# A change to a kernel

A Trainium2 kernel in raw Bass. Each change is traced through the code before it is run; then its result is given, and at the end why.

## The inputs

From the reference program:

~~~python
kernel_name = 'mk_adj_ffn_d1_adj_r2_10da6a'
_drawn_inputs = setup_inputs
def setup_inputs(seed: int=0):
    np.random.seed(seed)
    _w = jnp.asarray
    def _rec_inputs():
        import jax
        import jax.numpy as jnp
        _gk = jax.random.key(seed)
        x = -0.0002928 + 1 * jax.random.normal(jax.random.fold_in(_gk, 1), (128, 64, 128), jnp.float32)
        _a = jax.random.bernoulli(jax.random.fold_in(_gk, 2), 0.125, (64, 64))
        _a = jnp.logical_or(_a, jnp.swapaxes(_a, -1, -2))
        _a = jnp.logical_or(_a, jnp.eye(64, dtype=bool))
        adj = _a.astype(jnp.int32)
        return (x, adj)
    x, adj = _rec_inputs()
    def _L0_gnn_setup():
        import jax, jax.numpy as jnp
        import numpy as np
        ALPHA = 0.2
        key = jax.random.key(seed)
        k1, k2, k3, k4 = jax.random.split(key, 4)
        B, N, Din, Dout = (8, 1024, 128, 128)
        h = jax.random.normal(k1, (B, N, Din), dtype=jnp.float32)
        adj = jax.random.randint(k2, (N, N), 0, 2, dtype=jnp.int32)
        w_bound = float(np.sqrt(6.0 / (Din + Dout)))
        a_bound = float(np.sqrt(6.0 / (2 * Dout + 1)))
        W = jax.random.uniform(k3, (Din, Dout), dtype=jnp.float32, minval=-w_bound, maxval=w_bound)
        a = jax.random.uniform(k4, (2 * Dout, 1), dtype=jnp.float32, minval=-a_bound, maxval=a_bound)
        return {'h': h, 'adj': adj, 'W': W, 'a': a}
    _L0_gnn_all = _L0_gnn_setup()
    _L0_gnn_in = {k: v for k, v in _L0_gnn_all.items() if k in ('W', 'a')}
    del _L0_gnn_all
    def _L0_ffn_setup():
        import jax, jax.numpy as jnp
        import numpy as np
        B, S, D, H, E, K = (8, 4096, 128, 512, 8, 2)
        key = jax.random.key(seed)
        ks = jax.random.split(key, 7)
        s_in = 1.0 / np.sqrt(D)
        s_hid = 1.0 / np.sqrt(H)
        return {'x': jax.random.normal(ks[0], (B, S, D), dtype=jnp.float32), 'Wg': jax.random.uniform(ks[1], (E, D), jnp.float32, -s_in, s_in), 'bg': jax.random.uniform(ks[2], (E,), jnp.float32, -s_in, s_in), 'W1': jax.random.uniform(ks[3], (E, H, D), jnp.float32, -s_in, s_in), 'b1': jax.random.uniform(ks[4], (E, H), jnp.float32, -s_in, s_in), 'W2': jax.random.uniform(ks[5], (E, D, H), jnp.float32, -s_hid, s_hid), 'b2': jax.random.uniform(ks[6], (E, D), jnp.float32, -s_hid, s_hid)}
    _L0_ffn_all = _L0_ffn_setup()
    _L0_ffn_in = {k: v for k, v in _L0_ffn_all.items() if k in ('Wg', 'bg', 'W1', 'b1', 'W2', 'b2')}
    del _L0_ffn_all
    return {'x': x, 'adj': adj, 'L0_gnn_W': _L0_gnn_in['W'], 'L0_gnn_a': _L0_gnn_in['a'], 'L0_ffn_Wg': _L0_ffn_in['Wg'], 'L0_ffn_bg': _L0_ffn_in['bg'], 'L0_ffn_W1': _L0_ffn_in['W1'], 'L0_ffn_b1': _L0_ffn_in['b1'], 'L0_ffn_W2': _L0_ffn_in['W2'], 'L0_ffn_b2': _L0_ffn_in['b2']}
def setup_inputs(seed=0):
    import zlib
    import numpy as np
    out = dict(_drawn_inputs(seed))
    spreads = {}
    factors = {'L0_ffn_b1': 4.006, 'L0_ffn_b2': 3.186}
    for name, (base, spread) in spreads.items():
        noise = np.random.default_rng([zlib.crc32(name.encode()), seed]).standard_normal(out[name].shape)
        drawn = base * np.exp(spread * noise) if base else spread * noise
        out[name] = jnp.asarray(drawn.astype(out[name].dtype))
    for name, factor in factors.items():
        out[name] = (out[name] * factor).astype(out[name].dtype)
    return out
~~~

## The kernel

This version passes the check below. Parts that the changes do not touch are left out, as marked.

~~~python
import concourse.bass as bass
from concourse import mybir
from contextlib import ExitStack
F32 = mybir.dt.float32
F32R = mybir.dt.float32r
BF16 = mybir.dt.bfloat16
I32 = mybir.dt.int32
U32 = mybir.dt.uint32
ALU = mybir.AluOpType
ACT = mybir.ActivationFunctionType
AX = mybir.AxisListType.X
P = 128
NODES = 64
TOKENS = 128 * NODES
D = 128
H = 512
E = 8
SUB = 4
GROUP = SUB * P
GROUPS = TOKENS // GROUP
HC = H // P
WEIGHT, ID = D, D + 1
ROW = D + 2
CAP = TOKENS + GROUP
EPS = 1e-5
SLOPE = 0.2
AHEAD = 4
BATCHES = [slice(0, 1), slice(1, AHEAD)]
BATCH = AHEAD - 1
FULL = TOKENS // GROUP
BUFS = 4
QUADS = 7
POOL_SUMS = 4
FILL_STEP, FILL_NORM, FILL_TABLE = 3, 8, 45
EARLY_SUMS = 6
STAGES = 5
MASKED = -1e30
META = 4
FIRST = 1
HIGH, LOW = 9, 10
C_IDENT = 0
C_BEFORE = C_IDENT + P
C_EXPERT = C_BEFORE + P
C_BASE = C_EXPERT + 2 * SUB * E
C_TOKEN = C_BASE + SUB * E
C_PAD = C_TOKEN + 2 * SUB
C_FULL = C_PAD + SUB
C_END = C_FULL + FULL
def shape_constants(np):
    c = np.zeros((P, C_END), np.float32)
    c[:, C_IDENT:C_IDENT + P] = np.eye(P)
    c[:, C_BEFORE:C_BEFORE + P] = np.triu(np.ones((P, P)), 1)
    c[:, C_EXPERT:C_BASE] = np.tile(np.arange(E), 2 * SUB)
    c[:, C_BASE:C_TOKEN] = np.tile(np.arange(E) * CAP, SUB)
    for k in range(2):
        c[:, C_TOKEN + k * SUB:C_TOKEN + (k + 1) * SUB] = (np.arange(P)[:, None] * SUB + np.arange(SUB)[None, :]
                                                           + k * TOKENS - GROUP)
    c[:, C_PAD:C_FULL] = 2 * TOKENS + np.arange(P)[:, None] * SUB + np.arange(SUB)[None, :]
    c[:, C_FULL:C_END] = GROUP * (np.arange(FULL) + 1)
    return c
def gnn_moe_kernel(nc, x, adj, w, wt, a, wg_t, bg, w1_t, b1_t, w2_t, b2_t, consts, out):
    ctx = ExitStack()
    with ctx:
        def sb(name, shape, dt=F32):
            return ctx.enter_context(nc.sbuf_tensor(name, shape, dt))
        def sem(name):
            return ctx.enter_context(nc.semaphore(name))
        slots = nc.dram_tensor("expert_slots", [E * CAP, ROW], F32, kind="Internal").ap()
        moe_rows = nc.dram_tensor("moe_rows", [2 * TOKENS + GROUP, D], F32, kind="Internal").ap()
        moe_groups = moe_rows[0:2 * TOKENS, :].rearrange("(k g p s) d -> k g p (s d)", k=2, s=SUB, p=P)
        x_groups = x.rearrange("(g s p) d -> g p s d", s=SUB, p=P)
        out_groups = out.rearrange("(g s p) d -> g p s d", s=SUB, p=P)
        cst = sb("cst", [P, C_END])
        ident = cst[:, C_IDENT:C_IDENT + P]
        expert_no = cst[:, C_EXPERT:C_BASE].rearrange("p (k s e) -> p k s e", k=2, s=SUB)
        ident_b = sb("ident_b", [P, P], BF16)
# ... lines 77 to 84 left out
        wt_sb = sb("wt_sb", [P, D])
        a_sb = sb("a_sb", [P, 2])
        a_rep = sb("a_rep", [P, 2, P])
# ... lines 88 to 100 left out
        pad_rows = sb("pad_rows", [P, SUB, ROW])
# ... lines 102 to 148 left out
        count_f = sb("count_f", [P, GROUPS + 1, E])
        count_i = sb("count_i", [P, E], I32)
        blocks_f = sb("blocks_f", [P, E])
        blocks_i = sb("blocks_i", [P, E], I32)
        blocks_r = sb("blocks_r", [P, E])
        blocks_m = sb("blocks_m", [P, E])
        ones8 = sb("ones8", [P, E])
        until_f = sb("until_f", [P, E])
        until_i = sb("until_i", [P, E + 2], I32)
        late_f = sb("late_f", [P, GROUPS // 2 - 1])
        late_i = sb("late_i", [P, GROUPS // 2 - 1], I32)
        pairs_f = sb("pairs_f", [P, 1])
        short = sb("short", [P, FULL, 2, GROUPS // 2])
        due_f = sb("due_f", [P, FULL, 2])
        due_i = sb("due_i", [P, FULL, 2], I32)
        xs = sb("xs", [P, SUB, ROW])
        xh = sb("xh", [P, GROUP], F32R)
        xl = sb("xl", [P, GROUP], F32R)
        meta = sb("meta", [P, META, SUB, 2])
        hr = [v[:, :, :].rearrange("p s d -> p (s d)") for v in (z, score, prob, prob_t)]
        hh = sb("hh", [P, HC, GROUP], F32R)
        hl = sb("hl", [P, HC, GROUP], F32R)
        yb = sb("yb", [P, GROUP])
        ys = [hrelu, hexp, u, xn1]
        ysi = [sb(f"ysi{b}", [P, SUB], I32) for b in range(BUFS)]
        def moe_in(k, g):
            free = E if k == 0 else E - 1
            home = ((w1_raw, w2_raw), (w1_hi, w1_lo, w2_hi))[k][g // free][:, g % free]
            return home.bitcast(F32) if len(home.shape) == 2 else home.bitcast(F32).rearrange("p c d -> p (c d)")
        bank = [ctx.enter_context(nc.psum_tensor(f"bank{n}", [P, 512], F32)) for n in range(8)]
        ps_t1, ps_z, ps_wh, ps_tp, ps_av, ps_t3, ps_route, ps_setup = bank
        ps_gate, ps_rank, ps_count = ps_route[:, 0:SUB * E], ps_setup[:, 0:SUB * E], ps_setup[:, 64:64 + E]
        ps_h = bank[0:4]
        ps_x, ps_y, ps_yt = bank[4:7]
# ... lines 183 to 259 left out
        met = sem("met")
# ... lines 261 to 265 left out
        blocks_ok = sem("blocks_ok")
        late_ok = sem("late_ok")
        landed = sem("landed")
        pool_sum_ok = sem("pool_sum_ok")
        table_ok = sem("table_ok")
        pads_out = sem("pads_out")
        pad0_out = sem("pad0_out")
        xs_in = sem("xs_in")
        xs_ps = sem("xs_ps")
        xh_ok = sem("xh_ok")
        xl_ok = sem("xl_ok")
        meta_ok = sem("meta_ok")
        h_ps = sem("h_ps")
        r_ok = sem("r_ok")
# ... lines 280 to 290 left out
        due_met = sem("due_met")
        moe_got, moe_got1 = ([sem(f"{n}{g}") for g in range(GROUPS)] for n in ("moe_got", "moe_got1_"))
        x_in, rows_out = ([sem(f"{n}{q}") for q in range(2)] for n in ("x_in", "rows_out"))
        scattered = [sem(f"scattered{b}") for b in range(BUFS)]
        def tiles(ap):
            return ap[:, :].rearrange("p (t j) -> p t j", t=SUB)
        def later(n):
            return not isinstance(n, int) or n > 0
        def norms(gx):
            return 2 if not isinstance(gx, int) or gx + AHEAD < GROUPS else 1
        def by_steps(eng, step):
            def at(t):
                step(t, [t - n if 0 <= t - n < GROUPS else None for n in range(STAGES)], t % 2, t // 2)
            for t in range(LOW):
                at(t)
            with eng.Fori(LOW // 2, GROUPS // 2 - 1) as m:
                for q in range(2):
                    step(2 * m + q, [2 * m + (q - n) for n in range(STAGES)], q, m)
            for t in range(GROUPS - 2, GROUPS + STAGES - 1):
                at(t)
        def block_bound(eng, e):
            return eng.value_load(until_i[0:1, e:e + 1], min_val=1, max_val=TOKENS * 2 // GROUP + E)
        def block_bounds(eng):
            eng.wait_ge(table_ok, 1)
            return [0] + [block_bound(eng, e) for e in range(E)]
        def pairs_and_rest(eng):
            eng.wait_ge(table_ok, 1)
            return [eng.value_load(until_i[0:1, E + n:E + n + 1], min_val=1, max_val=most) for n, most in ((0, E), (1, 2))]
        def all_sent(eng, pairs, rest):
            for b in range(2):
                eng.wait_ge(scattered[b], pairs * (16 * SUB) + 16 * SUB * QUADS)
            eng.wait_ge(scattered[2], rest * (16 * SUB) + 16 * SUB * QUADS)
            eng.wait_ge(scattered[3], 16 * SUB * (QUADS + 1))
        block = ctx.enter_context(nc.Block())
        @block.sync
        def _(sp):
            sp.dma_start(a_sb[:, :], a).then_inc(c_a, 16)
            sp.dma_start(cst[:, :], consts).then_inc(c_cst, 16)
            sp.dma_start(x_all[:, 0, :, :], x_groups[0]).then_inc(x_in[0], 16)
            sp.dma_start(wt_sb[:, :], wt).then_inc(c_wt, 16)
            sp.wait_ge(int_zeros, 1)
            sp.dma_start(adj_i[0:NODES, 0:NODES], adj).then_inc(c_adj0, 16)
            sp.dma_start(adj_i[NODES:P, NODES:P], adj).then_inc(c_adj1, 16)
# ... lines 334 to 337 left out
            with sp.Fori(1, GROUPS // 2) as m:
                for q in range(2):
                    sp.wait_ge(x_in[q], 16 * m)
                    sp.dma_start(x_all[:, bass.ds(2 * m + q, 1), :, :],
                                 x_groups[bass.ds(2 * m + q, 1)].rearrange("g p s d -> p g s d")).then_inc(x_in[q], 16)
            sp.dma_start(w1_raw[:, :, :], w1_t).then_inc(c_w1, 16)
            sp.dma_start(w2_raw[:, :, :, :], w2_t).then_inc(c_w2, 16)
            sp.dma_start(b1_sb[:, :, :], b1_t).then_inc(c_b1, 16)
            sp.dma_start(b2_sb[:, :], b2_t).then_inc(c_b2, 16)
            def pass_on(m, q):
                g = 2 * m + q
                xn2_due, sent, passed = [v if isinstance(v, int) else nc.snap(v) for v in
                                         (SUB * g + SUB, 16 * 2 * SUB * m, 32 * g)]
                sp.wait_ge(xn2_ok, xn2_due)
                if later(m):
                    sp.wait_ge(rows_out[q], sent)
                if later(g):
                    sp.wait_ge(rowx_ok, passed)
                for k in range(2):
                    sp.dma_start(rows[q][:, k, :, 0:D], xn2[q][:, :, :]).then_inc(rowx_ok, 16)
# ... lines 358 to 360 left out
                for q in range(2):
                    pass_on(m, q)
            sp.wait_ge(pads_ok, 1)
            sp.wait_ge(table_ok, 1)
            n = sp.value_load(count_i[0:1, 0:1], min_val=0, max_val=TOKENS)
            sp.dma_start(slots[bass.ds(n, GROUP), :].rearrange("(p s) r -> p s r", s=SUB), pad_rows[:, :, :]).then_inc(pad0_out, 16)
            def load_block(first_row, i):
                sp.wait_ge(xs_ps, i + FIRST)
                sp.wait_ge(meta_ok, i + FIRST)
                sp.dma_start(xs[:, :, :], slots[bass.ds(first_row, GROUP), :].rearrange("(p s) r -> p s r", s=SUB)
                             ).then_inc(xs_in, 16)
            bounds = [0, block_bound(sp, 0)]
            with sp.Fori(0, bounds[1]) as i:
                own = nc.s_assert_within(i, 0, FULL - 1, skip_runtime_bounds_check_because="an expert has at most TOKENS tokens")
                for q in range(2):
                    due = sp.value_load(due_i[0:1, bass.ds(own, 1), q], min_val=16 * 2 * SUB, max_val=16 * 2 * SUB * (GROUPS // 2))
                    sp.wait_ge(rows_out[q], due)
                    sp.sem_inc(due_met, 1)
                sp.wait_ge(pad0_out, 16)
                load_block(own * GROUP, i)
            for q in range(2):
                sp.wait_ge(rows_out[q], 16 * 2 * SUB * (GROUPS // 2))
            for e in range(1, E):
                bounds.append(block_bound(sp, e))
                sp.wait_ge(pads_out, 16 * e)
                with sp.Fori(bounds[e], bounds[e + 1]) as i:
                    row = nc.s_assert_within((i - bounds[e]) * GROUP + e * CAP, e * CAP, (e + 1) * CAP - GROUP,
                                             skip_runtime_bounds_check_because="an expert has at most TOKENS tokens")
                    load_block(row, i)
            sp.wait_ge(xs_in, bounds[E] * 16)
            sp.sem_inc(xs_in, 16)
            def read_plane(k, g):
                sp.dma_start(moe_in(k, g), moe_groups[k, g]).then_inc((moe_got, moe_got1)[k][g], 16)
            sp.wait_ge(landed, bounds[E - 1])
            sp.sem_inc(due_met, 1)
            for g in range(GROUPS):
                read_plane(0, g)
            sp.wait_ge(late_ok, 4)
            for h in range(GROUPS // 2):
                due = bounds[E]
                if h < GROUPS // 2 - 1:
                    due = sp.value_load(late_i[0:1, h:h + 1], min_val=E - 1, max_val=TOKENS * 2 // GROUP + E)
                sp.wait_ge(landed, due)
                sp.sem_inc(due_met, 1)
                for g in (2 * h, 2 * h + 1):
                    read_plane(1, g)
        @block.gpsimd
        def _(pool):
            nc.gpsimd.memset(adj_i[:, :], 0).then_inc(int_zeros, 1)
            nc.gpsimd.memset(pad_rows[:, :, :], 0.0).then_inc(row_zeros, 1)
            pool.wait_ge(c_cst, 16)
            pool.wait_ge(row_zeros, 1)
            nc.gpsimd.tensor_copy(pad_rows[:, :, ID].bitcast(I32), cst[:, C_PAD:C_FULL]).then_inc(pads_ok, 1)
            def step(t, groups, q, m):
                gr = groups[4]
                if gr is not None:
                    pool.wait_ge(slot_ok, gr + 1)
                    pool.wait_ge(rowx_ok, 32 * (gr + 1))
                    pool.sem_inc(stood, 1)
                    for k in range(2):
                        for j in range(SUB):
                            nc.gpsimd.indirect_dma_start(
                                out=slots, out_offset=bass.IndirectOffsetOnAxis(
                                    ap=slot_i[q][:, k * SUB + j:k * SUB + j + 1], axis=0),
                                in_=rows[q][:, k, j, :], in_offset=None).then_inc(rows_out[q], 16)
            by_steps(pool, step)
            pairs, rest = pairs_and_rest(pool)
            def send_rows(i, b):
                pool.wait_ge(ys_ok, i + (FIRST + 2))
                pool.sem_inc(stood, 1)
                for t in range(SUB):
                    nc.gpsimd.indirect_dma_start(
                        out=moe_rows, out_offset=bass.IndirectOffsetOnAxis(ap=ysi[b][:, t:t + 1], axis=0),
                        in_=ys[b][:, t, :], in_offset=None).then_inc(scattered[b], 16)
            def land(b, sent):
                pool.wait_ge(scattered[b], sent * (16 * SUB))
                pool.sem_inc(landed, 1)
            def pool_sum(g):
                pool.wait_ge(moe_got[g], 16)
                x2 = x_all[:, g, :, :].rearrange("p s d -> p (s d)")
                nc.gpsimd.tensor_tensor(x2, x2, moe_in(0, g), ALU.add).then_inc(pool_sum_ok, 1)
            with pool.Fori(0, QUADS) as m:
                for b in range(BUFS):
                    send_rows(BUFS * m + b, b)
            for b in range(BUFS):
                pool.wait_ge(scattered[b], QUADS * (16 * SUB))
            pool.sem_inc(landed, BUFS * QUADS)
            with pool.Fori(0, pairs) as n:
                for b in range(2):
                    send_rows(2 * n + (BUFS * QUADS + b), b)
                for b in range(2):
                    land(b, n + (QUADS + 1))
            with pool.Fori(0, rest) as r:
                send_rows(2 * pairs + r + BUFS * QUADS, 2)
                land(2, r + (QUADS + 1))
            send_rows(2 * pairs + rest + BUFS * QUADS, 3)
            pool_sum(GROUPS - POOL_SUMS)
            land(3, QUADS + 1)
            for g in range(GROUPS - POOL_SUMS + 1, GROUPS):
                pool_sum(g)
        @block.scalar
        def _(act):
            nc.scalar.preload_act_table_set("natural_log_exp_and_others")
            act.wait_ge(c_cst, 16)
            nc.scalar.copy(act_scratch[:, :], cst[:, 0:1]).then_inc(yb_ok, FIRST)
            def high_halves(e):
                act.wait_ge(c_w1, 16)
                act.wait_ge(c_w2, 16)
                nc.scalar.copy(w1_hi[:, bass.ds(e, 1), :].rearrange("p e h -> p (e h)"),
                               w1_raw[:, bass.ds(e, 1), :].rearrange("p e h -> p (e h)"))
                nc.scalar.copy(w2_hi[:, bass.ds(e, 1), :, :].rearrange("p e c d -> p (e c d)"),
                               w2_raw[:, bass.ds(e, 1), :, :].rearrange("p e c d -> p (e c d)")).then_inc(hi_ok, 1)
            act.wait_ge(wa_ps, 1)
            nc.scalar.copy(w_a[:, :, :], ps_setup[:, 0:2 * P].rearrange("p (k j) -> p k j", k=2)).then_inc(wa_ok, 1)
            def first_root(b):
                n = BATCHES[b].stop - BATCHES[b].start
                act.wait_ge(var1_ok, b + 1)
                if b > 0:
                    act.wait_ge(rstd1_ok, b)
                nc.scalar.activation(log_v[:, 0:n, :], var1[:, BATCHES[b], :], ACT.Ln).then_inc(log1_ok, 1)
                act.wait_ge(log1_ok, b + 1)
                nc.scalar.activation(root[:, 0:n, :], log_v[:, 0:n, :], ACT.Exp, scale=-0.5).then_inc(root1_ok, 1)
            def step(t, groups, q, m):
# ... lines 484 to 532 left out
                if gx is not None:
# ... lines 534 to 536 left out
                    for j in range(SUB):
                        nc.scalar.activation(xn2[q][:, j, :], x_all[:, bass.ds(gx, 1), j, :].rearrange("p g d -> p (g d)"), ACT.Identity, bias=shift[:, j:j + 1],
                                             scale=rstds[:, bass.ds(gx, 1), 0, j]).then_inc(xn2_ok, 1)
                if g0 is not None:
                    act.wait_ge(wh_ps, g0 + 1)
                    nc.scalar.copy(wh[:, :, :], tiles(ps_wh)).then_inc(wh_ok, 1)
                if gx is not None:
# ... lines 544 to 546 left out
                    nc.scalar.copy(xn2_t[:, :], ps_t3[:, :]).then_inc(xn2_t_ok, 1)
                if isinstance(t, int) and t + 1 < len(BATCHES):
                    first_root(t + 1)
            by_steps(act, step)
            act.wait_ge(table_ok, 1)
            act.wait_ge(pads_ok, 1)
            act.wait_ge(c_b1, 16)
            act.wait_ge(c_b2, 16)
            def round_x(i):
                act.wait_ge(xs_ps, i + FIRST + 1)
                nc.scalar.copy(xh[:, :], ps_x[:, :]).then_inc(xh_ok, 1)
            round_x(0)
            bounds = [0]
            for e in range(E):
                bounds.append(block_bound(act, e))
                if e + 1 < E:
                    n = act.value_load(count_i[0:1, e + 1:e + 2], min_val=0, max_val=TOKENS)
                    act.dma_start(slots[bass.ds(n + (e + 1) * CAP, GROUP), :].rearrange("(p s) r -> p s r", s=SUB),
                                  pad_rows[:, :, :]).then_inc(pads_out, 16)
                with act.Fori(bounds[e], bounds[e + 1]) as i:
                    for c in range(HC):
                        act.wait_ge(h_ps, HC * i + (c + 1))
                        nc.scalar.activation(hr[c], ps_h[c][:, :], ACT.Relu, bias=b1_sb[:, e, c:c + 1]
                                             ).then_inc(r_ok, 1)
                        if c % 2:
                            nc.scalar.activation(hh[:, c, :], ps_h[c][:, :], ACT.Relu, bias=b1_sb[:, e, c:c + 1]
                                                 ).then_inc(hh_odd_ok, 1)
                    round_x(i + 1)
                    act.wait_ge(y_ps, i + 1)
                    nc.scalar.activation(yb[:, :], ps_y[:, :], ACT.Identity, bias=b2_sb[:, e:e + 1]
                                         ).then_inc(yb_ok, 1)
            for g in range(GROUPS):
                act.wait_ge(final_ok, g + 1)
                act.dma_start(out_groups[g], x_all[:, g, :, :]).then_inc(out_ok, 16)
            act.wait_ge(out_ok, 16 * GROUPS)
        @block.vector
        def _(dve):
            nc.vector.memset(ones_b[:, :], 1.0)
            nc.vector.memset(ones8[:, :], 1.0).then_inc(meta_ok, FIRST)
            nc.vector.memset(yb[:, :], 0.0).then_inc(ys_ok, FIRST + 1)
            nc.vector.memset(meta[:, :, :, :], 0.0)
            nc.vector.memset(count_f[:, 0, :], 0.0).then_inc(start_ok, 1)
            dve.wait_ge(c_cst, 16)
            nc.vector.tensor_copy(ident_b[:, :], ident)
            nc.vector.tensor_copy(before_b[:, :], cst[:, C_BEFORE:C_BEFORE + P])
            nc.vector.tensor_copy(token_f[:, :, :], cst[:, C_TOKEN:C_PAD].rearrange("p (k s) -> p k s", k=2))
# ... lines 593 to 604 left out
            def first_stats(b):
# ... lines 606 to 615 left out
                dve.wait_ge(aggr1_ok, b + 1)
                nc.vector.tensor_scalar(var1[:, BATCHES[b], :], mv1[:, BATCHES[b], :, 1], EPS, None, ALU.add).then_inc(var1_ok, 1)
            def first_rstd(b):
                n = BATCHES[b].stop - BATCHES[b].start
                dve.wait_ge(root1_ok, b + 1)
                nc.vector.tensor_tensor(square[:, 0:n, :], root[:, 0:n, :], root[:, 0:n, :], ALU.mult).then_inc(square1_ok, 1)
                dve.wait_ge(square1_ok, 2 * b + 1)
                nc.vector.scalar_tensor_tensor(square[:, 0:n, :], square[:, 0:n, :], -0.5, var1[:, BATCHES[b], :], ALU.mult, ALU.mult
                                               ).then_inc(square1_ok, 1)
                dve.wait_ge(square1_ok, 2 * b + 2)
                nc.vector.scalar_tensor_tensor(rstd1[:, BATCHES[b], :], square[:, 0:n, :], 1.5, root[:, 0:n, :], ALU.add, ALU.mult
                                               ).then_inc(rstd1_ok, 1)
            def step(t, groups, q, m):
# ... lines 629 to 631 left out
                if gr is not None:
                    dve.wait_ge(rank_ps, gr + 1)
                    dve.wait_ge(base_ok, gr + 1)
                    nc.vector.tensor_tensor(rank[:, :, :], ps_rank.rearrange("p (t e) -> p t e", t=SUB),
                                            base[:, :, :], ALU.add).then_inc(rank_ok, 1)
                    nc.vector.tensor_tensor(count_f[:, bass.ds(gr + 1, 1), :].rearrange("p g e -> p (g e)"), ps_count,
                                            count_f[:, bass.ds(gr, 1), :].rearrange("p g e -> p (g e)"), ALU.add
# ... lines 639 to 648 left out
                if gr is not None:
# ... lines 650 to 652 left out
                    with nc.allow_low_precision(reason="one term of a sum is a slot's number, the others are zero"):
                        nc.vector.tensor_reduce(slot_i[q][:, :], slot_p[:, :, :, :].rearrange("p k t e -> p (k t) e"),
                                                AX, ALU.add).then_inc(slot_ok, 1)
                if gx is not None and norms(gx) > 1:
                    dve.wait_ge(x_in[q], 16 * (m + 2))
# ... lines 658 to 668 left out
                if g1 is not None:
                    dve.wait_ge(score_ok, g1 + 1)
                    nc.vector.tensor_reduce(neg_max[:, :], score[:, :, :], AX, ALU.max, negate=True).then_inc(neg_ok, 1)
                if gx is not None:
                    dve.wait_ge(u_ok, gx + 1)
                    nc.vector.scalar_tensor_tensor(x_all[:, bass.ds(gx, 1), :, :].rearrange("p g s d -> p (g s) d"),
                                                   u[:, :, :], -1.0,
                                                   x_all[:, bass.ds(gx, 1), :, :].rearrange("p g s d -> p (g s) d"),
                                                   ALU.add, ALU.add).then_inc(x2_ok, 1)
                if gx is not None:
                    dve.wait_ge(x2_ok, gx + 1)
# ... lines 680 to 704 left out
                if gl is not None:
                    if later(gl):
                        dve.wait_ge(rowid_ok, gl)
                        dve.wait_ge(token_ok, gl)
                    nc.vector.tensor_scalar(token_f[:, :, :], token_f[:, :, :], float(GROUP), None, ALU.add).then_inc(token_ok, 1)
                if gx is not None:
                    for j in range(SUB):
# ... lines 712 to 725 left out
                if gl is not None:
# ... lines 727 to 729 left out
                    nc.vector.tensor_tensor(logit[:, :, :], ps_gate.rearrange("p (t e) -> p t e", t=SUB),
                                            bg_sb[:, None, :].to_broadcast([P, SUB, E]), ALU.add).then_inc(logit_ok, 1)
                    dve.wait_ge(logit_ok, gl + 1)
                    dve.sem_inc(met, 1)
# ... lines 734 to 736 left out
                    dve.wait_ge(top_ok, gl + 1)
                    nc.vector.tensor_tensor(gap[:, :], top[:, :, 1], top[:, :, 0], ALU.subtract).then_inc(gap_ok, 1)
                    for j in range(SUB):
                        last = nc.vector.max_index(top_i[:, j, :], top[:, j, :], logit[:, j, :])
# ... lines 741 to 761 left out
                if gx is not None:
                    dve.wait_ge(root2_ok, gx + 1)
                    n = norms(gx)
                    nc.vector.tensor_tensor(square2[:, 0:n, :], root2[:, 0:n, :], root2[:, 0:n, :], ALU.mult).then_inc(square2_ok, 1)
                if gl is not None:
                    dve.wait_ge(gape_ok, gl + 1)
                    nc.vector.tensor_scalar(gap_1[:, :], gap_e[:, :], 1.0, None, ALU.add).then_inc(gap1_ok, 1)
                if gx is not None:
                    dve.wait_ge(square2_ok, 2 * gx + 1)
                    nc.vector.scalar_tensor_tensor(square2[:, 0:n, :], square2[:, 0:n, :], -0.5, var2[:, 0:n, :], ALU.mult, ALU.mult
                                                   ).then_inc(square2_ok, 1)
                if gl is not None:
                    if later(m + (q - 2)):
                        dve.wait_ge(rows_out[1 - q], 16 * 2 * SUB * (m + (q - 2)))
                    dve.wait_ge(gap1_ok, gl + 1)
                    nc.vector.reciprocal(rows[1 - q][:, 0, :, WEIGHT], gap_1[:, :]).then_inc(p1_ok, 1)
                if gx is not None:
                    dve.wait_ge(square2_ok, 2 * gx + 2)
                    if later(gx):
                        dve.wait_ge(xn2_ok, SUB * gx)
                    nc.vector.scalar_tensor_tensor(rstds[:, bass.ds(gx, 1), 0:n, :].rearrange("p g k s -> p (g k) s"), square2[:, 0:n, :],
                                                   1.5, root2[:, 0:n, :], ALU.add, ALU.mult).then_inc(rstd2_ok, 1)
                if gl is not None:
                    dve.wait_ge(p1_ok, gl + 1)
# ... lines 786 to 792 left out
                if gl is not None:
# ... lines 794 to 797 left out
                    nc.vector.scalar_tensor_tensor(rows[1 - q][:, 1, :, ID].bitcast(I32), above[:, :], -float(TOKENS), token_f[:, 1, :],
                                                   ALU.mult, ALU.add).then_inc(rowid_ok, 1)
                if isinstance(t, int) and t + 1 < len(BATCHES):
                    first_stats(t + 1)
# ... lines 802 to 805 left out
            def low_halves(e):
                dve.wait_ge(hi_ok, e + 1)
                for lo, raw, hi in ((w1_lo[:, bass.ds(e, 1), :], w1_raw[:, bass.ds(e, 1), :], w1_hi[:, bass.ds(e, 1), :]),
                                    (w2_lo[:, bass.ds(e, 1), :, :], w2_raw[:, bass.ds(e, 1), :, :],
                                     w2_hi[:, bass.ds(e, 1), :, :])):
                    flat = "p e h -> p (e h)" if raw is not None and len(raw.shape) == 3 else "p e c d -> p (e c d)"
                    last = nc.vector.tensor_tensor(lo.rearrange(flat), raw.rearrange(flat), hi.rearrange(flat).bitcast(F32),
                                                   ALU.subtract)
                last.then_inc(lo_ok, 1)
# ... lines 815 to 819 left out
            dve.wait_ge(blocks_ok, 1)
            nc.vector.tensor_scalar(blocks_i[:, :], blocks_f[:, :], 0.5 - 0.5 / GROUP, None, ALU.subtract).then_inc(blocks_ok, 1)
            dve.wait_ge(blocks_ok, 2)
            nc.vector.tensor_copy(blocks_r[:, :], blocks_i[:, :]).then_inc(blocks_ok, 1)
            dve.wait_ge(blocks_ok, 3)
            nc.vector.tensor_scalar(blocks_m[:, :], blocks_r[:, :], 1.0, None, ALU.max).then_inc(blocks_ok, 1)
            dve.wait_ge(blocks_ok, 4)
            nc.vector.tensor_tensor_scan(until_f[:, :], ones8[:, :], blocks_m[:, :], 0.0, ALU.mult, ALU.add).then_inc(blocks_ok, 1)
            dve.wait_ge(blocks_ok, 5)
            nc.vector.tensor_copy(until_i[:, 0:E], until_f[:, :])
# ... lines 830 to 833 left out
            nc.vector.tensor_tensor(short[:, :, :, :], cst[:, C_FULL:C_END][:, :, None, None].to_broadcast([P, FULL, 2, GROUPS // 2]),
                                    count_f[:, 0:GROUPS, 0].rearrange("p (m q) -> p q m", q=2)[:, None, :, :]
                                    .to_broadcast([P, FULL, 2, GROUPS // 2]), ALU.is_gt).then_inc(blocks_ok, 1)
            dve.wait_ge(blocks_ok, 7)
            nc.vector.scalar_tensor_tensor(blocks_f[:, 0:1], pairs_f[:, :], -2.0, until_f[:, E - 1:E], ALU.mult, ALU.add
                                           ).then_inc(blocks_ok, 1)
            dve.wait_ge(blocks_ok, 8)
            nc.vector.tensor_reduce(due_f[:, :, :], short[:, :, :, :], AX, ALU.add).then_inc(blocks_ok, 1)
            dve.wait_ge(blocks_ok, 9)
            nc.vector.tensor_scalar(until_i[:, E + 1:E + 2], blocks_f[:, 0:1], float(BUFS * QUADS + 1), None, ALU.subtract)
            dve.wait_ge(blocks_ok, 10)
            nc.vector.tensor_scalar(due_i[:, :, :], due_f[:, :, :], 16.0 * 2 * SUB, 16.0 * 2 * SUB, ALU.mult, ALU.max
                                    ).then_inc(table_ok, 1)
            pairs, rest = pairs_and_rest(dve)
            def low_x(i):
                dve.wait_ge(xh_ok, i + 1)
                nc.vector.tensor_tensor(xl[:, :], ps_x[:, :], xh[:, :].bitcast(F32), ALU.subtract).then_inc(xl_ok, 1)
            def keep_meta(i):
                dve.wait_ge(xs_in, 16 * (i + 1))
                nc.vector.tensor_copy(meta[:, bass.ds(i & (META - 1), 1), :, :].rearrange("p n t k -> p (n t) k"),
                                      xs[:, :, WEIGHT:ROW]).then_inc(meta_ok, 1)
            def weigh(i, b, sent):
                kept = (i + META) & (META - 1)
                dve.wait_ge(meta_ok, i + FIRST + 1)
                dve.wait_ge(yt_ps, i + 2)
                if later(sent):
                    dve.wait_ge(scattered[b], sent * (16 * SUB))
                nc.vector.tensor_tensor(ys[b][:, :, :], tiles(ps_yt), meta[:, bass.ds(kept, 1), :, 0].rearrange("p n t -> p (n t)")
                                        [:, :, None].to_broadcast([P, SUB, D]), ALU.mult)
                nc.vector.tensor_copy(ysi[b][:, :], meta[:, bass.ds(kept, 1), :, 1].rearrange("p n t -> p (n t)").bitcast(I32)
                                      ).then_inc(ys_ok, 1)
            def halve_hidden(i):
                dve.wait_ge(ys_ok, i + FIRST)
                for c in range(HC):
                    if c % 2 == 0:
                        dve.wait_ge(r_ok, HC * i + (c + 1))
                        nc.vector.tensor_copy(hh[:, c, :], hr[c]).then_inc(hh_even_ok, 1)
                    if c == 0:
                        keep_meta(i + 1)
                    if c % 2 == 0:
                        dve.wait_ge(hh_even_ok, HC // 2 * i + (c // 2 + 1))
                    else:
                        dve.wait_ge(hh_odd_ok, HC // 2 * i + (c // 2 + 1))
                    nc.vector.tensor_tensor(hl[:, c, :], hr[c], hh[:, c, :].bitcast(F32), ALU.subtract
                                            ).then_inc(hl_ok, 1)
                low_x(i + 1)
            def turn(i, b, sent):
                halve_hidden(i + 1)
                weigh(i, b, sent)
            nc.vector.tensor_scalar(late_f[:, :], count_f[:, 2:GROUPS:2, E - 1], float(GROUP - 1), 1.0 / GROUP, ALU.add, ALU.mult
                                    ).then_inc(late_ok, 1)
            dve.wait_ge(late_ok, 1)
            nc.vector.tensor_scalar(late_i[:, :], late_f[:, :], 0.5 - 0.5 / GROUP, None, ALU.subtract).then_inc(late_ok, 1)
            dve.wait_ge(late_ok, 2)
            nc.vector.tensor_copy(late_f[:, :], late_i[:, :]).then_inc(late_ok, 1)
            dve.wait_ge(late_ok, 3)
            nc.vector.tensor_tensor(late_i[:, :], late_f[:, :], until_f[:, E - 2:E - 1].to_broadcast([P, GROUPS // 2 - 1]), ALU.add
                                    ).then_inc(late_ok, 1)
            keep_meta(0)
            low_x(0)
            halve_hidden(0)
            for b in range(BUFS):
                turn(b, b, 0)
            with dve.Fori(1, QUADS) as m:
                for b in range(BUFS):
                    turn(BUFS * m + b, b, m)
            with dve.Fori(0, pairs) as n:
# ... lines 901 to 904 left out
            def low_sum(g):
                dve.wait_ge(moe_got[g], 16)
                x2 = x_all[:, g, :, :].rearrange("p s d -> p (s d)")
                nc.vector.tensor_tensor(x2, x2, moe_in(0, g), ALU.add).then_inc(sum_ok, 1)
            for g in range(EARLY_SUMS):
                low_sum(g)
# ... lines 911 to 913 left out
            for g in range(GROUPS):
# ... lines 915 to 919 left out
                x2 = x_all[:, g, :, :].rearrange("p s d -> p (s d)")
                nc.vector.tensor_tensor(x2, x2, moe_in(1, g), ALU.add).then_inc(final_ok, 1)
        @block.tensor
        def _(pe):
            pe.wait_ge(c_cst, 16)
            pe.wait_ge(c_wt, 16)
            pe.wait_ge(a_rep_ok, 1)
            nc.tensor.matmul(ps_setup[:, 0:P], wt_sb[:, :], a_rep[:, 0, :], start=True, stop=True).then_inc(xs_ps, FIRST)
            nc.tensor.matmul(ps_setup[:, P:2 * P], wt_sb[:, :], a_rep[:, 1, :], start=True, stop=True).then_inc(wa_ps, 1)
            def fill(tile, n):
                for _ in range(n):
                    nc.tensor.matmul(tiles(tile), ident_b[:, :], mask_b[:, :, :], start=True, stop=True)
            def step(t, groups, q, m):
                g0, g1, gx, gl, _ = groups
# ... lines 934 to 997 left out
                if gx is not None:
# ... lines 999 to 1003 left out
                    for j in range(SUB):
                        last = nc.tensor.matmul(ps_gate[:, j * E:(j + 1) * E], xn2_t[:, j * P:(j + 1) * P], wg_sb[:, :],
                                                start=True, stop=True)
                    last.then_inc(gate_ps, 1)
            by_steps(pe, step)
            pe.wait_ge(table_ok, 1)
            pe.wait_ge(z_ok, GROUPS)
            fill(ps_z, FILL_TABLE)
            bounds = block_bounds(pe)
            def transpose_x(i):
                pe.wait_ge(xs_in, 16 * (i + 1))
                for t in range(SUB):
                    last = nc.tensor.transpose(ps_x[:, t * P:(t + 1) * P], xs[:, t, 0:D], ident)
                last.then_inc(xs_ps, 1)
            def transpose_y(i):
                pe.wait_ge(yb_ok, i + (FIRST + 1))
                pe.wait_ge(ys_ok, i + (1 + FIRST))
                for t in range(SUB):
                    last = nc.tensor.transpose(ps_yt[:, t * D:(t + 1) * D], yb[:, t * P:(t + 1) * P], ident)
                last.then_inc(yt_ps, 1)
            transpose_x(0)
# ... lines 1025 to 1049 left out
def kernel(x, adj, L0_gnn_W, L0_gnn_a, L0_ffn_Wg, L0_ffn_bg, L0_ffn_W1, L0_ffn_b1, L0_ffn_W2, L0_ffn_b2):
# ... lines 1051 to 1053 left out
    def laid(v):
        return np.ascontiguousarray(v)
# ... lines 1056 to 1071 left out
    aps = {n: nc.dram_tensor(n, v.shape, mybir.dt.from_np(v.dtype), kind="ExternalInput").ap() for n, v in arrays.items()}
    out = nc.dram_tensor("out", (TOKENS, D), F32, kind="ExternalOutput").ap()
# ... lines 1074 to 1077 left out
~~~

## The check

Each version is built for the chip and then run in the instruction-level simulator with its race detector on. The run must end, and the outputs must be finite and agree with the reference within bounds. A version can fail by a data race, a semaphore race, a deadlock, NaN or inf, wrong values, a read of memory that it has not written, or a refusal by the build. The simulator fills memory that was never written with NaN and refuses most reads of bytes that still belong to an earlier tile.

## Change 1, to the kernel above

~~~diff
--- before.py
+++ after.py
@@ -36,6 +36,7 @@
 STAGES = 5
 MASKED = -1e30
 META = 4
+SLOTS = 4
 FIRST = 1
 HIGH, LOW = 9, 10
 C_IDENT = 0
@@ -155,13 +156,13 @@
         ones8 = sb("ones8", [P, E])
         until_f = sb("until_f", [P, E])
         until_i = sb("until_i", [P, E + 2], I32)
-        late_f = sb("late_f", [P, GROUPS // 2 - 1])
-        late_i = sb("late_i", [P, GROUPS // 2 - 1], I32)
+        late_f = sb("late_f", [P, GROUPS // 2 - 1, 2])
+        late_i = sb("late_i", [P, GROUPS // 2 - 1, 2], I32)
         pairs_f = sb("pairs_f", [P, 1])
         short = sb("short", [P, FULL, 2, GROUPS // 2])
         due_f = sb("due_f", [P, FULL, 2])
         due_i = sb("due_i", [P, FULL, 2], I32)
-        xs = sb("xs", [P, SUB, ROW])
+        xs = sb("xs", [P, SLOTS, SUB, ROW])
         xh = sb("xh", [P, GROUP], F32R)
         xl = sb("xl", [P, GROUP], F32R)
         meta = sb("meta", [P, META, SUB, 2])
@@ -324,6 +325,7 @@
         block = ctx.enter_context(nc.Block())
         @block.sync
         def _(sp):
+            sp.sem_inc(xs_in, 16)
             sp.dma_start(a_sb[:, :], a).then_inc(c_a, 16)
             sp.dma_start(cst[:, :], consts).then_inc(c_cst, 16)
             sp.dma_start(x_all[:, 0, :, :], x_groups[0]).then_inc(x_in[0], 16)
@@ -365,10 +367,11 @@
             n = sp.value_load(count_i[0:1, 0:1], min_val=0, max_val=TOKENS)
             sp.dma_start(slots[bass.ds(n, GROUP), :].rearrange("(p s) r -> p s r", s=SUB), pad_rows[:, :, :]).then_inc(pad0_out, 16)
             def load_block(first_row, i):
-                sp.wait_ge(xs_ps, i + FIRST)
-                sp.wait_ge(meta_ok, i + FIRST)
-                sp.dma_start(xs[:, :, :], slots[bass.ds(first_row, GROUP), :].rearrange("(p s) r -> p s r", s=SUB)
-                             ).then_inc(xs_in, 16)
+                sp.wait_ge(xs_ps, i + 1)
+                sp.wait_ge(meta_ok, i + 1)
+                sp.wait_ge(xs_in, 16 * i + 16)
+                sp.dma_start(xs[:, bass.ds(i & (SLOTS - 1), 1), :, :].rearrange("p n s r -> p (n s) r"),
+                             slots[bass.ds(first_row, GROUP), :].rearrange("(p s) r -> p s r", s=SUB)).then_inc(xs_in, 16)
             bounds = [0, block_bound(sp, 0)]
             with sp.Fori(0, bounds[1]) as i:
                 own = nc.s_assert_within(i, 0, FULL - 1, skip_runtime_bounds_check_because="an expert has at most TOKENS tokens")
@@ -387,23 +390,20 @@
                     row = nc.s_assert_within((i - bounds[e]) * GROUP + e * CAP, e * CAP, (e + 1) * CAP - GROUP,
                                              skip_runtime_bounds_check_because="an expert has at most TOKENS tokens")
                     load_block(row, i)
-            sp.wait_ge(xs_in, bounds[E] * 16)
+            sp.wait_ge(xs_in, bounds[E] * 16 + 16)
             sp.sem_inc(xs_in, 16)
             def read_plane(k, g):
                 sp.dma_start(moe_in(k, g), moe_groups[k, g]).then_inc((moe_got, moe_got1)[k][g], 16)
-            sp.wait_ge(landed, bounds[E - 1])
-            sp.sem_inc(due_met, 1)
-            for g in range(GROUPS):
-                read_plane(0, g)
             sp.wait_ge(late_ok, 4)
-            for h in range(GROUPS // 2):
-                due = bounds[E]
-                if h < GROUPS // 2 - 1:
-                    due = sp.value_load(late_i[0:1, h:h + 1], min_val=E - 1, max_val=TOKENS * 2 // GROUP + E)
-                sp.wait_ge(landed, due)
-                sp.sem_inc(due_met, 1)
-                for g in (2 * h, 2 * h + 1):
-                    read_plane(1, g)
+            for k in range(2):
+                for h in range(GROUPS // 2):
+                    due = bounds[E - 1 + k]
+                    if h < GROUPS // 2 - 1:
+                        due = sp.value_load(late_i[0:1, h:h + 1, k], min_val=1, max_val=TOKENS * 2 // GROUP + E)
+                    sp.wait_ge(landed, due)
+                    sp.sem_inc(due_met, 1)
+                    for g in (2 * h, 2 * h + 1):
+                        read_plane(k, g)
         @block.gpsimd
         def _(pool):
             nc.gpsimd.memset(adj_i[:, :], 0).then_inc(int_zeros, 1)
@@ -425,16 +425,17 @@
                                 in_=rows[q][:, k, j, :], in_offset=None).then_inc(rows_out[q], 16)
             by_steps(pool, step)
             pairs, rest = pairs_and_rest(pool)
-            def send_rows(i, b):
+            def send_rows(i, b, landings=()):
                 pool.wait_ge(ys_ok, i + (FIRST + 2))
                 pool.sem_inc(stood, 1)
                 for t in range(SUB):
+                    if t == SUB // 2 and landings:
+                        for of, sent in landings:
+                            pool.wait_ge(scattered[of], sent * (16 * SUB))
+                        pool.sem_inc(landed, 1)
                     nc.gpsimd.indirect_dma_start(
                         out=moe_rows, out_offset=bass.IndirectOffsetOnAxis(ap=ysi[b][:, t:t + 1], axis=0),
                         in_=ys[b][:, t, :], in_offset=None).then_inc(scattered[b], 16)
-            def land(b, sent):
-                pool.wait_ge(scattered[b], sent * (16 * SUB))
-                pool.sem_inc(landed, 1)
             def pool_sum(g):
                 pool.wait_ge(moe_got[g], 16)
                 x2 = x_all[:, g, :, :].rearrange("p s d -> p (s d)")
@@ -442,20 +443,18 @@
             with pool.Fori(0, QUADS) as m:
                 for b in range(BUFS):
                     send_rows(BUFS * m + b, b)
-            for b in range(BUFS):
+            for b in range(BUFS - 1):
                 pool.wait_ge(scattered[b], QUADS * (16 * SUB))
-            pool.sem_inc(landed, BUFS * QUADS)
+            pool.sem_inc(landed, BUFS * QUADS - 1)
             with pool.Fori(0, pairs) as n:
-                for b in range(2):
-                    send_rows(2 * n + (BUFS * QUADS + b), b)
-                for b in range(2):
-                    land(b, n + (QUADS + 1))
+                send_rows(2 * n + BUFS * QUADS, 0, ((3, QUADS), (1, n + QUADS)))
+                send_rows(2 * n + (BUFS * QUADS + 1), 1, ((0, n + (QUADS + 1)),))
             with pool.Fori(0, rest) as r:
-                send_rows(2 * pairs + r + BUFS * QUADS, 2)
-                land(2, r + (QUADS + 1))
-            send_rows(2 * pairs + rest + BUFS * QUADS, 3)
+                send_rows(2 * pairs + r + BUFS * QUADS, 2, ((1, pairs + QUADS), (2, r + QUADS)))
+            send_rows(2 * pairs + rest + BUFS * QUADS, 3, ((2, rest + QUADS),))
             pool_sum(GROUPS - POOL_SUMS)
-            land(3, QUADS + 1)
+            pool.wait_ge(scattered[3], (QUADS + 1) * (16 * SUB))
+            pool.sem_inc(landed, 1)
             for g in range(GROUPS - POOL_SUMS + 1, GROUPS):
                 pool_sum(g)
         @block.scalar
@@ -553,7 +552,7 @@
             act.wait_ge(c_b1, 16)
             act.wait_ge(c_b2, 16)
             def round_x(i):
-                act.wait_ge(xs_ps, i + FIRST + 1)
+                act.wait_ge(xs_ps, i + SLOTS + 1)
                 nc.scalar.copy(xh[:, :], ps_x[:, :]).then_inc(xh_ok, 1)
             round_x(0)
             bounds = [0]
@@ -582,7 +581,7 @@
         @block.vector
         def _(dve):
             nc.vector.memset(ones_b[:, :], 1.0)
-            nc.vector.memset(ones8[:, :], 1.0).then_inc(meta_ok, FIRST)
+            nc.vector.memset(ones8[:, :], 1.0).then_inc(meta_ok, SLOTS)
             nc.vector.memset(yb[:, :], 0.0).then_inc(ys_ok, FIRST + 1)
             nc.vector.memset(meta[:, :, :, :], 0.0)
             nc.vector.memset(count_f[:, 0, :], 0.0).then_inc(start_ok, 1)
@@ -849,12 +848,13 @@
                 dve.wait_ge(xh_ok, i + 1)
                 nc.vector.tensor_tensor(xl[:, :], ps_x[:, :], xh[:, :].bitcast(F32), ALU.subtract).then_inc(xl_ok, 1)
             def keep_meta(i):
-                dve.wait_ge(xs_in, 16 * (i + 1))
+                dve.wait_ge(xs_in, 16 * (i + 2))
                 nc.vector.tensor_copy(meta[:, bass.ds(i & (META - 1), 1), :, :].rearrange("p n t k -> p (n t) k"),
-                                      xs[:, :, WEIGHT:ROW]).then_inc(meta_ok, 1)
+                                      xs[:, bass.ds(i & (SLOTS - 1), 1), :, WEIGHT:ROW].rearrange("p n t k -> p (n t) k")
+                                      ).then_inc(meta_ok, 1)
             def weigh(i, b, sent):
                 kept = (i + META) & (META - 1)
-                dve.wait_ge(meta_ok, i + FIRST + 1)
+                dve.wait_ge(meta_ok, i + SLOTS + 1)
                 dve.wait_ge(yt_ps, i + 2)
                 if later(sent):
                     dve.wait_ge(scattered[b], sent * (16 * SUB))
@@ -880,14 +880,14 @@
             def turn(i, b, sent):
                 halve_hidden(i + 1)
                 weigh(i, b, sent)
-            nc.vector.tensor_scalar(late_f[:, :], count_f[:, 2:GROUPS:2, E - 1], float(GROUP - 1), 1.0 / GROUP, ALU.add, ALU.mult
+            nc.vector.tensor_scalar(late_f[:, :, :], count_f[:, 2:GROUPS:2, E - 2:E], float(GROUP - 1), 1.0 / GROUP, ALU.add, ALU.mult
                                     ).then_inc(late_ok, 1)
             dve.wait_ge(late_ok, 1)
-            nc.vector.tensor_scalar(late_i[:, :], late_f[:, :], 0.5 - 0.5 / GROUP, None, ALU.subtract).then_inc(late_ok, 1)
+            nc.vector.tensor_scalar(late_i[:, :, :], late_f[:, :, :], 0.5 - 0.5 / GROUP, None, ALU.subtract).then_inc(late_ok, 1)
             dve.wait_ge(late_ok, 2)
-            nc.vector.tensor_copy(late_f[:, :], late_i[:, :]).then_inc(late_ok, 1)
+            nc.vector.tensor_copy(late_f[:, :, :], late_i[:, :, :]).then_inc(late_ok, 1)
             dve.wait_ge(late_ok, 3)
-            nc.vector.tensor_tensor(late_i[:, :], late_f[:, :], until_f[:, E - 2:E - 1].to_broadcast([P, GROUPS // 2 - 1]), ALU.add
+            nc.vector.tensor_tensor(late_i[:, :, :], late_f[:, :, :], until_f[:, None, E - 3:E - 1].to_broadcast([P, GROUPS // 2 - 1, 2]), ALU.add
                                     ).then_inc(late_ok, 1)
             keep_meta(0)
             low_x(0)
@@ -924,7 +924,7 @@
             pe.wait_ge(c_cst, 16)
             pe.wait_ge(c_wt, 16)
             pe.wait_ge(a_rep_ok, 1)
-            nc.tensor.matmul(ps_setup[:, 0:P], wt_sb[:, :], a_rep[:, 0, :], start=True, stop=True).then_inc(xs_ps, FIRST)
+            nc.tensor.matmul(ps_setup[:, 0:P], wt_sb[:, :], a_rep[:, 0, :], start=True, stop=True).then_inc(xs_ps, SLOTS)
             nc.tensor.matmul(ps_setup[:, P:2 * P], wt_sb[:, :], a_rep[:, 1, :], start=True, stop=True).then_inc(wa_ps, 1)
             def fill(tile, n):
                 for _ in range(n):
@@ -1011,9 +1011,11 @@
             fill(ps_z, FILL_TABLE)
             bounds = block_bounds(pe)
             def transpose_x(i):
-                pe.wait_ge(xs_in, 16 * (i + 1))
+                pe.wait_ge(xs_in, 16 * (i + 2))
+                pe.sem_inc(met, 1)
                 for t in range(SUB):
-                    last = nc.tensor.transpose(ps_x[:, t * P:(t + 1) * P], xs[:, t, 0:D], ident)
+                    last = nc.tensor.transpose(ps_x[:, t * P:(t + 1) * P],
+                                               xs[:, bass.ds(i & (SLOTS - 1), 1), t, 0:D].rearrange("p n d -> p (n d)"), ident)
                 last.then_inc(xs_ps, 1)
             def transpose_y(i):
                 pe.wait_ge(yb_ok, i + (FIRST + 1))
~~~

### Trace

1. The diff in order.
- `SLOTS = 4`. `late_f`/`late_i` become [P,7,2]. `xs` becomes [P,4,4,130].
- SP: `sem_inc(xs_in, 16)` at the start; `load_block` waits for i+1 on `xs_ps` and `meta_ok`, adds a wait for 16*i+16 on `xs_in`, and writes slot i&3. The closing wait gains 16.
- SP read-back: both planes use `late_i[.., h, k]`.
- Pool: `send_rows` takes landings inside a block; `land` is gone and `landed` starts at 27.
- ACT: `round_x` waits for i+SLOTS+1. DVE: `meta_ok` starts at 4; `keep_meta`, `weigh` and the late table change.
- PE: `xs_ps` starts at 4; `transpose_x` reads slot i&3, waits for 16*(i+2) and increments `met`.

2. Can a load overwrite a slot that is still read? Load i waits `xs_ps >= i+1` and `meta_ok >= i+1`. Both start at 4. Load 0 sees 4 >= 1; load 3 needs 4; load 4 needs 5, so transpose 0 and keep 0 are complete, and slot 0 is free. Load 20 needs 21, so items 0..16 are complete, and 16&3 = 20&3 = 0. Each semaphore has one incrementing engine in the printed lines. Closed.

3. Can increments of two loads mix on `xs_in`? The Trainium skill's DMA page warns that two transfers in flight on one semaphore can pass a wait early. The new `sp.wait_ge(xs_in, 16 * i + 16)` precedes each start: load 0 needs 16 (given by SP's own increment), load 1 needs 32, so load 0 has landed. Only one load is ever in flight. Readers of block i wait for 16*(i+2): 32 for block 0, exactly after load 0.
With N blocks in all, the last load brings 16*(N+1); SP waits for that and adds 16, giving 16*(N+2), which `keep_meta(N)` needs; a `transpose_x(N)` needs the same. They read slot N&3, filled by block N-4, since N >= 29. That is written memory, and no load follows.

4. The same page says that a DMA semaphore must be 0 at first DMA use; here it is 16. Does the count break? The increment is on the issuing queue, far ahead of load 0, whose own wait for 16 consumes it, and every threshold is shifted by it. The arithmetic holds. Whether a builder check objects to a nonzero start is not shown, and it remains a small risk.

5. ACT: `round_x(0)` needs 5 = 4 + one transpose. `round_x(N)` needs N+5, given by transposes 0..N. `weigh(0)` needs `meta_ok` 5, after `keep_meta(0)`. The META ring is unchanged: while `weigh(i)` reads slot i&3, the latest keep is i+2. Closed.

6. Views. `xs[:, ds, :, WEIGHT:ROW]` has slot stride 4*130 = 520 and row stride 130, so (n t) merges into one stride. The load's `p (n s) r` merges likewise, and the PE operand has n = 1 and 128 contiguous floats, all 128 partitions from dim 0. All are legal for their engines. PE's `sem_inc(met, 1)` adds to a semaphore that DVE also increments; no printed line waits on `met`. Some step bodies are left out, so the check stops at the printed lines.

7. Running loads ahead: can `pads_out` mix two pad writes? ACT issues the pad write for expert e+1 only after `round_x(bounds[e])`, hence after SP passed `wait_ge(pads_out, 16 * e)` and loaded that block. The next pad write comes after the earlier one landed. SP's wait for 16*(e+1) is answered by ACT at the start of expert e, with no need for a later load. No cycle.

8. Landings, by hand. After 28 blocks, scattered[0..2] >= 7*64 and `landed` = 27: blocks 0..26. Pair n=0: waits scattered[3] >= 448 and scattered[1] >= 448, `landed` = 28, block 27 included. Then scattered[0] >= 512 gives 29, block 28 included. Pair n: scattered[1] >= (n+7)*64 covers block 27+2n. Rest r=0: scattered[1] >= (pairs+7)*64 covers the last pair block. The last block waits scattered[2] >= (rest+7)*64 and gives N-1; the closing wait gives N. Every count means that all earlier blocks landed.

9. In rest r=1, two transfers of the current block are already issued on scattered[2] when Pool waits for 8*64. Can they fill the count in place of the previous block's? `send_rows` first waits for `ys_ok`, and DVE's `weigh` writes buffer 2 only after `wait_ge(scattered[b], sent * 64)`. The calls' `sent` in the rest loop is in left-out lines, but reuse of buffer 2 already depended on that wait, since DVE's write was not held by `land` on Pool. With it, 512 is reached before the two are issued. The same argument covers buffers 0 and 1 now that `land` no longer holds Pool: their transfers begin after the earlier count was complete. It closes on that wait.

10. Does Pool block itself? `pool_sum(12)` needs plane 0 of h=6, due at most bounds[7] <= N-1, and `landed` is N-1 by then. Groups 13 to 15 need at most bounds[7] too. SP's `late_ok` wait for 4 is met before DVE's `keep_meta(0)` and needs no block. No hang.

11. Late table. count_f[:, 2:16:2, 6:8] is [P,7,2]; the until columns are 5 and 6. For k=0, due = until[5] + ceil(count of expert 6 after groups 0..2h+1, over 512). Ceiling: count 0 gives .998-.499 = .499, so 0; 1 gives .501, so 1; 512 gives 1.499, so 1. Plane 0 held experts up to 6 only, since the passing code read it all at bounds[E-1], and slots follow group order. At h=7 due is bounds[7]. For k=1 the values are as before, with bounds[8] = N at the end. Minimum 1 is below until[5] >= 6. Values hold.

12. Plane 0 now lands in `w1_raw`/`w2_raw` while expert 6 may still run. Are these bytes read then? The splits read raw into hi and lo; the printed expert loops on ACT and DVE never call them, and the due count follows DVE's block work. PE's expert body is left out. Plane 1, which uses hi/lo of experts 0..6, still waits for at least until[6]. In DRAM the reads of settled rows run beside scatters to other rows, as plane 1's did beside expert 7.

13. Space: `xs` grows by 6240 B per partition, the late pair by 56 B. The total cannot be formed, as declarations are left out; the large printed buffers suggest some room. SP makes 14 table loads into registers instead of 7, another builder matter not shown.

14. No fault is found. The riskiest access is the load into slot i&3, closed by `sp.wait_ge(xs_ps, i + 1)` with the start value SLOTS and by the `meta_ok` wait; next is the in-block wait on scattered[2], closed through `ys_ok`. The forecast is a pass, with residual risk in the semaphore counts and space.

Verdict before the run: it passes the check (chance of passing: 77 in 100).

### Result

The version was refused by the build.

~~~text
AssertionError: a register-held lhsT / LDWEIGHTS address is not supported with float32 operands
  line 1076, in kernel: gnn_moe_kernel(nc, **aps, out=out)
  line 922, in gnn_moe_kernel: @block.tensor
  line 1039, in _: transpose_x(i + 1)
  line 1017, in transpose_x: last = nc.tensor.transpose(ps_x[:, t * P:(t + 1) * P],
~~~

## Trying a fix

The builder refuses the transposes called as `transpose_x(i + 1)`: their address is register-held and their operands are float32. In `nc.tensor.transpose` the data is the stationary operand, the lhsT of the message. The change's `xs[:, bass.ds(i & (SLOTS - 1), 1), t, 0:D]` puts that operand's address in a register; before, `xs[:, t, 0:D]` was fixed. Step 6 took the view as legal. A repair must give PE a fixed address while `xs` keeps four slots. DVE already reads each slot through a register in `keep_meta`, so it can copy the block to a fixed tile there and tell PE through `meta_ok`. `xn2[0]` serves without new space, once `rowx_ok` reaches 32 * GROUPS. Each copy must also wait for the previous transpose. No other printed matmul or transpose in the block loops has a register-held stationary operand.

~~~diff
--- before.py
+++ after.py
@@ -850,4 +850,7 @@
             def keep_meta(i):
                 dve.wait_ge(xs_in, 16 * (i + 2))
+                dve.wait_ge(xs_ps, i + SLOTS)
+                nc.vector.tensor_copy(xn2[0][:, :, :],
+                                      xs[:, bass.ds(i & (SLOTS - 1), 1), :, 0:D].rearrange("p n t d -> p (n t) d"))
                 nc.vector.tensor_copy(meta[:, bass.ds(i & (META - 1), 1), :, :].rearrange("p n t k -> p (n t) k"),
                                       xs[:, bass.ds(i & (SLOTS - 1), 1), :, WEIGHT:ROW].rearrange("p n t k -> p (n t) k")
@@ -890,4 +893,5 @@
             nc.vector.tensor_tensor(late_i[:, :, :], late_f[:, :, :], until_f[:, None, E - 3:E - 1].to_broadcast([P, GROUPS // 2 - 1, 2]), ALU.add
                                     ).then_inc(late_ok, 1)
+            dve.wait_ge(rowx_ok, 32 * GROUPS)
             keep_meta(0)
             low_x(0)
@@ -1012,9 +1016,8 @@
             bounds = block_bounds(pe)
             def transpose_x(i):
-                pe.wait_ge(xs_in, 16 * (i + 2))
+                pe.wait_ge(meta_ok, i + SLOTS + 1)
                 pe.sem_inc(met, 1)
                 for t in range(SUB):
-                    last = nc.tensor.transpose(ps_x[:, t * P:(t + 1) * P],
-                                               xs[:, bass.ds(i & (SLOTS - 1), 1), t, 0:D].rearrange("p n d -> p (n d)"), ident)
+                    last = nc.tensor.transpose(ps_x[:, t * P:(t + 1) * P], xn2[0][:, t, :], ident)
                 last.then_inc(xs_ps, 1)
             def transpose_y(i):
~~~

PE's operand is fixed again. `meta_ok` at i+5 follows the copy of block i, and `xs_ps` at i+4 means transposes 0 to i-1 are done, so neither side overruns the other. Space does not grow. The new risk is a cycle: DVE copies block i+1 after the first Relu of block i, so PE must likely issue those matmuls before `transpose_x(i + 1)`, in left-out lines. The dtype of `xn2` and faults the refusal hid also remain; a pass is likely. Chance of passing: 73 in 100.

The patched version passed the check.

The run confirms that PE's fixed operand builds and that the copy's order holds in the simulator; it was not run on a chip. The patch cures the fault and keeps four slots. It gives up PE reading the ring directly. The order that "Each copy must also wait" asks for was already there: `low_x(i)`, which comes before `keep_meta(i + 1)`, waits through `xh_ok` for transpose i, so the added wait on `xs_ps` is redundant. The place of `transpose_x(i + 1)` among PE's matmuls was assumed, since its lines are left out; so was the end of any use of `xn2[0]` in left-out lines. A separate fixed tile would also do, if the space allows it.

## Why change 1 failed

The message itself supplies the rule, and the Trainium skill's TensorE page settles the operand's role: a transpose computes `in.T @ identity`, a matmul `lhsT.T @ rhs`. `transpose_x(0)` escapes, since a Python integer makes its slot constant; only the loop's argument is a runtime value. Before the change, the single buffer was indexed by the Python integer `t` alone. The semaphore counts play no part.

On a chip. The build refuses this version, so no program exists and nothing reaches a chip.

The trace in hindsight. Step 6 went wrong. It looked at the same operand, noted "n = 1 and 128 contiguous floats, all 128 partitions from dim 0", and concluded "All are legal for their engines". It tested only strides and partitions. It never separated the constant slot of `transpose_x(0)` from the runtime slot inside the loop, nor asked for the operand's role and dtype. Step 14's "No fault is found" and its forecast of a pass rested on this.

The printed code showed two of the three before the run: `xs` takes the default `F32` of `sb`, and it is the transposed input. The third, that `i & (SLOTS - 1)` is a register value in the loop, could be inferred: the call is in left-out lines, but the block counts come from `block_bounds(pe)`, which loads them at run time. The dynamic slices of `xs` in the SP load and in DVE's `keep_meta` are not matmul weights, so they are no precedent.

Recounting steps 2, 3, 8, 10 and 11 gives the same numbers, but they bore on a program that was not built. The patched version keeps the ring, the landings and the late table, and it passed. It also keeps the nonzero start of `xs_in` that step 4 called a small risk, so this check accepts it.

To carry over. When a change indexes a buffer that TensorE reads by a runtime value, such as a ring's slot in a `Fori` loop, check for each matmul or transpose which operand is lhsT, the operands' dtype, and whether the address of lhsT is now held in a register: with float32 operands this build refuses it.
